# Four-layer graph network with residual layer norm over a dense adjacency

A Trainium2 kernel in Tile, and a series of changes to it. Each change is traced through the code, then its result is given.

The kernel works on 4096 nodes with 128 features, so `NT` is 32, `NB` is 8, and `chunk` streams the adjacency from HBM in blocks of 512 by 512. In `layer0`, VectorE turns each chunk into a bf16 mask, TensorE accumulates score sums into `pden` tiles and weighted features into `pacc` tiles, and `scores` turns the sums of a row block into `e`, `den` and the factor `xe` that scales `hw`. Blocks above the diagonal are summed later from kept chunks or in the second pass over `again`, and `finish` divides, adds the residual and normalizes. Tile inserts the semaphores from the order of the code, while `in_order` also chains the matmuls of the later part of `layer0` in code order. `bad` collects negative entries and scores out of range, and `flag` reports them; the later layers reuse the `state` tiles.

## The inputs

The reference program's inputs, by name, type and shape:

~~~text
x: float32 [4096, 128]
adj: float32 [4096, 4096]
L0_gnn_W: float32 [128, 128]
L0_gnn_a: float32 [256, 1]
L1_gnn_W0: float32 [3, 128, 256]
L1_gnn_b0: float32 [256]
L1_gnn_W1: float32 [3, 256, 128]
L1_gnn_b1: float32 [128]
L2_gnn_weight: float32 [128, 128]
L2_gnn_att_src: float32 [1, 4, 32]
L2_gnn_att_dst: float32 [1, 4, 32]
L2_gnn_bias: float32 [128]
L3_gnn_W_self: float32 [128, 128]
L3_gnn_W_neigh: float32 [128, 128]
~~~

## The kernel

This version passes the check below. Parts that the changes do not touch are left out, as marked.

~~~python
from collections import deque
from contextlib import ExitStack
import numpy as np
import concourse.bass as bass
import concourse.tile as tile
from concourse import mybir
from concourse.masks import make_identity
from concourse._compat import with_exitstack
F32 = mybir.dt.float32
BF16 = mybir.dt.bfloat16
I32 = mybir.dt.int32
AF = mybir.ActivationFunctionType
ALU = mybir.AluOpType
AX = mybir.AxisListType
PSUM = bass.MemoryType.PSUM
P = 128
IB = 512
TB = IB // P
WB = 2 * IB
OWN, OWN4 = 704, 576
LN_EPS = 1e-5
ALPHA = 0.2
E_MAX = 60.0
GAP = 64.0
@with_exitstack
def adj_resnorm_d4(ctx: ExitStack, tc: tile.TileContext, x_in, xT_in, adj, adjT, w0g, w0gT, a0, w1a, b1a,
                   w1b, b1b, w2, w2T, att_src, att_dst, b2, w3s, w3n, out):
    nc = tc.nc
    N, F = x_in.shape
    NT = N // P
    NB = N // IB
    NW = N // WB
    HID = w1a.shape[2]
    HH = HID // P
    H = att_src.shape[1]
    FO = F // H
    const = ctx.enter_context(tc.tile_pool(name="const", bufs=1))
    state = ctx.enter_context(tc.tile_pool(name="state", bufs=1))
    small = ctx.enter_context(tc.tile_pool(name="small", bufs=3))
    def load_const(src, shape, name):
        t = const.tile(shape, F32, name=name)
        nc.scalar.dma_start(t, src)
        return t
    x = state.tile([P, NT, F], F32, name="x")
    xT = state.tile([P, N], F32, name="xT")
    W0T = load_const(w0gT, [P, F], "W0T")
    A0 = load_const(a0, [P, 2], "A0")
    W0 = load_const(w0g, [P, F], "W0")
    for g in range(NB):
        nc.scalar.dma_start(xT[:, g * IB:(g + 1) * IB], xT_in[:, g * IB:(g + 1) * IB])
    B1A, B1B, W2 = [const.tile(shape, F32, name=name) for name, shape in (("B1A", [P, HH]), ("B1B", [P, 1]), ("W2", [P, F]))]
    ATS, ATD, B2R = [const.tile(shape, F32, name=name) for name, shape in (("ATS", [P, 1]), ("ATD", [P, 1]), ("B2R", [P, F]))]
    W2S = const.tile([P, F + H], F32, name="W2S")
    W3 = const.tile([P, 2, F], F32, name="W3")
    ident = const.tile([P, P], F32, name="ident")
    make_identity(nc, ident)
    eps = const.tile([P, 1], F32, name="eps")
    nc.vector.memset(eps, LN_EPS)
    ones = const.tile([P, 1], F32, name="ones")
    nc.vector.memset(ones, 1.0)
    rdeg = const.tile([P, NT], F32, name="rdeg")
    mv = const.tile([P, NT, 2], F32, name="mv")
    es = const.tile([P, NT, H], F32, name="es")
    cs = const.tile([P, NT, H], F32, name="cs")
    deg = const.tile([P, NT, NW + 1], F32, name="deg")
    flag = const.tile([1, 1], I32, name="flag")
    WD = const.tile([P, 96], F32, name="WD")
    selD = const.tile([96, H, P], BF16, name="selD")
    def later_inputs():
        for t, src in ((B1A, b1a), (B1B, b1b), (W2, w2), (ATS, att_src.rearrange("o h f -> (h f) o")),
                       (ATD, att_dst.rearrange("o h f -> (h f) o")), (B2R, b2.to_broadcast([P, F])), (W2S[:, 0:F], w2T),
                       (W3[:, 0, :], w3n), (W3[:, 1, :], w3s)):
            tc.keep_in_program_order(nc.sync.dma_start(t, src))
    def later_constants(psum, name):
        with tc.tile_pool(name="setup", bufs=1) as pool:
            att = pool.tile([P, 2, H], F32, name="att")
            nc.vector.memset(att, 0.0)
            for h in range(H):
                hp = slice(h * FO, (h + 1) * FO)
                for s, v in enumerate((ATS, ATD)):
                    tc.keep_in_program_order(nc.vector.tensor_copy(att[hp, s, h:h + 1], v[hp, :]))
            nc.vector.memset(WD, 0.0)
            pw = psum.tile([P, 2, H], F32, name=name)
            nc.tensor.matmul(pw, W2, att.rearrange("p s h -> p (s h)"), start=True, stop=True)
            nc.vector.tensor_copy(W2S[:, F:F + H], pw[:, 0, :])
            for part in range(3):
                nc.vector.tensor_copy(WD[:, 32 * part:32 * part + H], pw[:, 1, :])
            rows = pool.tile([96, H], F32, name="rows")
            nc.vector.tensor_reduce(rows, ident[0:96, :].rearrange("p (q c) -> p c q", q=4)[:, 0:H, 0:3], AX.X, ALU.add)
            nc.vector.tensor_copy(selD, rows[:, :, None].to_broadcast([96, H, P]))
            tc.keep_in_program_order(nc.vector.tensor_tensor(W3[:, 1, :], W3[:, 1, :], ident, ALU.add))
            mean = pool.tile([P, P], F32, name="mean")
            nc.vector.memset(mean, 1.0 / F)
            pw = psum.tile([P, 2 * F], F32, name=name)
            nc.tensor.matmul(pw, mean, W3.rearrange("p s f -> p (s f)"), start=True, stop=True)
            nc.vector.tensor_sub(W3.rearrange("p s f -> p (s f)"), W3.rearrange("p s f -> p (s f)"), pw)
    def chunk(pool, src, ib, c, name="chunk"):
        t = pool.tile([P, TB, IB], F32, name=name)
        nc.sync.dma_start(t, src[ib, c])
        return t
    def transpose4(pool, name, src):
        p = pool.tile([P, TB, P], F32, name=name)
        for k in range(TB):
            nc.tensor.transpose(p[:, k, :], src(k), ident)
        return p
    def stats(r, t):
        st = small.tile([P, 6], F32, name="st")
        nc.vector.bn_stats(st, r)
        nc.vector.bn_aggr(mv[:, t, :], st)
    def normalize(r, ts):
        s = small.tile([P, len(ts)], F32, name="rstd")
        nc.scalar.activation(s, mv[:, ts[0]:ts[-1] + 1, 1], AF.Sqrt, bias=eps)
        nc.vector.reciprocal(s, s)
        for k, t in enumerate(ts):
            nc.vector.tensor_scalar(r[:, k, :], r[:, k, :], mv[:, t, 0:1], s[:, k:k + 1],
                                    op0=ALU.subtract, op1=ALU.mult)
    def normalize_x(g, pool, name):
        normalize(x[:, g * TB:(g + 1) * TB, :], range(g * TB, (g + 1) * TB))
        p = transpose4(pool, name, lambda k: x[:, g * TB + k, :])
        nc.scalar.copy(xT[:, g * IB:(g + 1) * IB], p.rearrange("p k i -> p (k i)"))
    def layer0_general(ps_acc, ps_tr, ps_mm):
        nc.scalar.dma_start(xT, xT_in)
        nc.scalar.dma_start(x, x_in.rearrange("(t p) f -> p t f", p=P))
        with tc.tile_pool(name="g0", bufs=1) as l0:
            hw = state.tile([P, NT, F], F32, name="hw", tag="v")
            ep = l0.tile([P, N], F32, name="ep")
            em = l0.tile([P, N], F32, name="em")
            with tc.tile_pool(name="g0a", bufs=2) as l0a, tc.tile_pool(name="g0ld", bufs=4) as ld:
                u = l0a.tile([P, NT, 2], F32, name="u", bufs=1)
                for g in range(NB):
                    blk = slice(g * IB, (g + 1) * IB)
                    pT = ps_acc.tile([P, IB], F32, name="pacc")
                    nc.tensor.matmul(pT, W0, xT[:, blk], start=True, stop=True)
                    hwT = l0a.tile([P, IB], F32, name="hwT")
                    nc.scalar.copy(hwT, pT)
                    pn = ps_mm.tile([P, TB, F], F32, name="pmm")
                    for k in range(TB):
                        nc.tensor.matmul(pn[:, k, :], xT[:, g * IB + k * P:g * IB + (k + 1) * P], W0,
                                         start=True, stop=True)
                    nc.vector.tensor_copy(hw[:, g * TB:(g + 1) * TB, :], pn)
                    pu = ps_tr.tile([P, TB, 2], F32, name="ptr")
                    for k in range(TB):
                        nc.tensor.matmul(pu[:, k, :], hwT[:, k * P:(k + 1) * P], A0, start=True, stop=True)
                    nc.vector.tensor_copy(u[:, g * TB:(g + 1) * TB, :], pu)
                up = l0a.tile([P, NT, 2, 3], BF16, name="up", bufs=1)
                un = l0a.tile([P, NT, 2, 3], BF16, name="un", bufs=1)
# ... lines 147 to 152 left out
                sel = l0a.tile([6, 2, P], F32, name="sel", bufs=1)
                nc.vector.memset(sel, 0.0)
                nc.vector.memset(sel[0:3, 0, :], 1.0)
                nc.vector.tensor_scalar(sel[:, 1, :], sel[:, 0, :], -1.0, 1.0, op0=ALU.mult, op1=ALU.add)
                for ib in range(NB):
                    pe = ps_acc.tile([6, IB], F32, name="pacc")
                    for c in range(NB):
                        a = chunk(ld, adjT, ib, c)
                        pos = l0a.tile([P, TB, IB], BF16, name="pos")
                        neg = l0a.tile([P, TB, IB], BF16, name="neg")
# ... lines 163 to 170 left out
                    parts = l0a.tile([6, IB], F32, name="parts")
                    nc.scalar.copy(parts, pe)
                    for s, e in ((0, ep), (1, em)):
                        pb = ps_mm.tile([P, IB], F32, name="pmm")
# ... lines 175 to 178 left out
                lo = l0a.tile([P, 2], F32, name="lo", bufs=1)
# ... lines 180 to 184 left out
            with tc.tile_pool(name="g0r", bufs=2) as l0r:
                for t in range(NT):
                    a = l0r.tile([P, N], F32, name="arow")
                    nc.sync.dma_start(a.rearrange("p (w i) -> p w i", w=NW), adj[:, t // 2, :, t % 2, :].rearrange("w p i -> p w i"))
                    s = l0r.tile([P, N], F32, name="s")
                    m = small.tile([P, 1], F32, name="m")
                    mq = small.tile([P, 4], F32, name="mq")
                    nc.vector.scalar_tensor_tensor(s, a, 0.0, ep, op0=ALU.is_gt, op1=ALU.mult)
                    for h in range(4):
                        q = slice(h * N // 4, (h + 1) * N // 4)
                        sn = l0r.tile([P, N // 4], F32, name="sn")
                        nc.vector.scalar_tensor_tensor(sn, a[:, q], 0.0, em[:, q], op0=ALU.is_lt, op1=ALU.mult)
                        nc.vector.tensor_tensor_reduce(s[:, q], s[:, q], sn, 1.0, 0.0, ALU.add, ALU.max,
                                                       accum_out=mq[:, h:h + 1])
                    nc.vector.tensor_reduce(m, mq, AX.X, ALU.max)
                    nc.vector.tensor_scalar_mul(m, m, -1.0)
                    z = small.tile([P, 1], F32, name="zr")
# ... lines 202 to 204 left out
                    gT = l0r.tile([P, NT, P], F32, name="gT", bufs=1)
                    po = ps_acc.tile([P, F], F32, name="pacc")
# ... lines 207 to 209 left out
                    for jt in range(NT):
                        nc.tensor.matmul(po, gT[:, jt, :], hw[:, jt, :], start=jt == 0, stop=jt == NT - 1)
                    nc.vector.scalar_tensor_tensor(x[:, t, :], po, z, x[:, t, :], op0=ALU.mult, op1=ALU.add)
                    stats(x[:, t, :], t)
            for g in range(NB):
                normalize_x(g, ps_tr, "ptr")
    def layer0(ld, ps_acc, ps_tr, ps_mm):
        with tc.tile_pool(name="l0", bufs=1) as l0, tc.tile_pool(name="l0w", bufs=2) as l0w, \
                tc.tile_pool(name="l0k", bufs=3) as l0k, \
                tc.tile_pool(name="ps_den", bufs=2, space=PSUM) as ps_den:
            hw = state.tile([P, NT, F], F32, name="hw", tag="v")
            numT = state.tile([P, N], F32, name="numT", tag="yn")
            edges = xT
            u = l0.tile([P, NT, 2], F32, name="u")
            both = l0.tile([P, NT, 32], BF16, name="both")
            xp = l0.tile([P, NT, 32], BF16, name="xp")
            e = l0.tile([P, NT], F32, name="e")
            xe = l0.tile([P, NT], F32, name="xe")
            den = l0.tile([P, NT], F32, name="den")
            bad = l0.tile([P, NB * NB + 2], F32, name="bad")
            sel = l0.tile([P, 2], F32, name="sel")
            nc.vector.memset(both, 0.0)
            nc.vector.memset(xp, 0.0)
            for col in range(2):
                nc.vector.tensor_reduce(sel[:, col:col + 1],
                                        ident.rearrange("p (q c) -> p q c", q=4)[:, :, 3 * col:3 * col + 3],
                                        AX.XY, ALU.add)
            def split3(dst, col, v):
                for part in range(3):
                    nc.vector.tensor_copy(dst[:, :, col + part], v)
                    if part < 2:
                        nc.vector.tensor_sub(v, v, dst[:, :, col + part])
            def masks(a, pinned=False):
                pos = l0w.tile([P, TB, IB], BF16, name="pos", bufs=5)
                r = nc.vector.tensor_scalar(pos, a, 0.0, None, op0=ALU.is_gt)
                if pinned:
                    tc.keep_in_program_order(r)
                return pos
            nought = l0.tile([P, P], BF16, name="nought")
            nc.vector.memset(nought, 0.0)
            def keep_busy(moving, n):
                idle = ps_tr.tile([P, IB], F32, name="ptr")
                for k in range(n):
                    nc.tensor.matmul(idle, nought, moving(k), start=True, stop=True)
            keep_busy(lambda k: xp.rearrange("p t c -> p (t c)")[:, 0:IB], 28)
            WA = l0.tile([P, F + 4], F32, name="WA")
            nc.vector.memset(WA[:, F + 2:F + 4], 0.0)
            pw = ps_mm.tile([P, 2], F32, name="pmm")
            nc.tensor.matmul(pw, W0T, A0, start=True, stop=True)
            nc.vector.tensor_copy(WA[:, 0:F], W0)
            nc.vector.tensor_copy(WA[:, F:F + 2], pw)
            begun = []
            for g in range(NB):
                for half in range(2):
                    two = slice(g * TB + 2 * half, g * TB + 2 * half + 2)
                    pn = ps_mm.tile([P, 2, F + 4], F32, name="pmm")
                    for k in range(2):
                        t = g * TB + 2 * half + k
                        nc.tensor.matmul(pn[:, k, :], xT[:, t * P:(t + 1) * P], WA, start=True, stop=True)
                    nc.vector.tensor_copy(u[:, two, :], pn[:, :, F:F + 2])
                    nc.vector.tensor_copy(hw[:, two, :], pn[:, :, 0:F])
                if g % 2:
                    a = chunk(ld, adjT, 0, 3 + g // 2)
                    begun.append((a, masks(a, True)))
                if g % 4 == 3:
                    half = slice((g - 3) * TB, (g + 1) * TB)
                    split3(both[:, half, :], 0, u[:, half, 0])
            def count_bad(a, n):
                junk = l0w.tile([P, TB, IB], mybir.dt.float8e4, name="junk", bufs=1)
                nc.scalar.activation(junk, a, AF.Relu, scale=-1.0, accum_out=bad[:, n:n + 1], saturate=False)
            ordered = []
            def in_order(r):
                if ordered:
                    if ordered[-1] is not None:
                        tc.add_manual_dep(r.ins, ordered[-1].ins.name, mybir.DependencyInfo(
                            mybir.DependencyClass.NoSync, mybir.DependencyReason.DATA), reason="in_order")
                    ordered.append(r)
            def edge_sums(pe, pos, j, wgt, first, last):
                for k in range(TB):
                    in_order(nc.tensor.matmul(pe[32 * k:32 * k + 32, :], wgt[:, j * TB + k, :], pos[:, k, :],
                                              start=first, stop=last))
            def columns(parts):
                pc = ps_tr.tile([P, TB, 2], F32, name="ptr")
                for k in range(TB):
                    in_order(nc.tensor.matmul(pc[:, k, :], parts[:, k * P:(k + 1) * P], sel, start=True, stop=True))
                return pc
            def product(p, j, a, first, last):
                for k in range(TB):
                    in_order(nc.tensor.matmul(p, hw[:, j * TB + k, :], a[:, k, :], start=first and k == 0,
                                              stop=last and k == TB - 1))
            def diagonal_sums(i, p, pe, a, pos):
                edge_sums(pe, pos, i, xp, True, True)
                nc.scalar.copy(edges[:, i * IB:(i + 1) * IB], pe)
            def diagonal_product(i, p, pe, a, pos):
                product(p, i, a, i == 0, True)
                nc.scalar.copy(numT[:, i * IB:(i + 1) * IB], p)
            def add(i, p, pe):
                for acc, part in ((numT, p), (edges, pe)):
                    blk = acc[:, i * IB:(i + 1) * IB]
                    nc.vector.tensor_add(blk, part, blk)
            def above_sums(i, kept):
                pe = ps_mm.tile([P, IB], F32, name="pmm")
                for n, (j, a) in enumerate(kept):
                    edge_sums(pe, masks(a), j, xp, n == 0, n == len(kept) - 1)
                blk = edges[:, i * IB:(i + 1) * IB]
                nc.vector.tensor_add(blk, pe, blk)
            def above_products(i, kept):
                p = ps_acc.tile([P, IB], F32, name="pacc")
                for n, (j, a) in enumerate(kept):
                    product(p, j, a, n == 0, n == len(kept) - 1)
                blk = numT[:, i * IB:(i + 1) * IB]
                nc.vector.tensor_add(blk, p, blk)
            def scores(i, pe):
                tb = slice(i * TB, (i + 1) * TB)
                parts = l0w.tile([P, IB], F32, name="parts", bufs=1)
                (nc.vector.tensor_copy if i < 4 else nc.scalar.copy)(parts, pe)
                sums = columns(parts)
                nc.vector.tensor_copy(e[:, tb], sums[:, :, 0])
                nc.vector.tensor_copy(den[:, tb], sums[:, :, 1])
                nc.vector.scalar_tensor_tensor(e[:, tb], e[:, tb], ALPHA, e[:, tb], op0=ALU.mult, op1=ALU.max)
                nc.vector.tensor_scalar(xe[:, tb], e[:, tb], -E_MAX, E_MAX, op0=ALU.max, op1=ALU.min)
                nc.scalar.activation(xe[:, tb], xe[:, tb], AF.Exp)
                nc.vector.tensor_mul(hw[:, tb, :], hw[:, tb, :], xe[:, tb][:, :, None].to_broadcast([P, TB, F]))
                split3(xp[:, tb, :], 3, xe[:, tb])
                nc.vector.tensor_copy(both[:, tb, 3:6], xp[:, tb, 3:6])
            rest = None
            kept = {}
            for i in range(3):
                p = None
                pe = ps_den.tile([P, IB], F32, name="pden")
                order = [*range(i + 3, NB), *range(i - 1), i + 1, i + 2, *range(max(i - 1, 0), i + 1)]
                kept[i], known = [], []
                for n, j in enumerate(order):
# ... lines 343 to 355 left out
                    count_bad(a, i * NB + n)
                    if n == 1 and rest:
                        diagonal_product(*rest)
                        diagonal_sums(*rest)
                    if n == 2 and i == 2:
                        above_sums(0, kept[0][:1])
                        above_products(0, kept[0][:1])
                    if j <= i and p is None and n > 0:
                        p = ps_acc.tile([P, IB], F32, name="pacc")
                    if j < i:
                        known.append((j, a))
                    while n > 0 and known:
                        j, a = known.pop(0)
                        product(p, j, a, j == 0, False)
                scores(i, pe)
                rest = (i, p, pe, own, pos)
            kept[0] = kept[0][1:]
            waiting = []
            ordered.append(None)
            for i in range(3, NB):
                if i == 4:
# ... lines 377 to 379 left out
                pe = ps_den.tile([P, IB], F32, name="pden")
                p = None
                def sums_of(i, j, pe, first, last, pool=None, name="chunk"):
                    a = chunk(pool or ld, adjT, i, j, name)
                    pos = masks(a)
                    edge_sums(pe, pos, j, both, first, last)
                    count_bad(a, i * NB + j)
                    return j, a, pos
# ... lines 388 to 391 left out
                for g, group in enumerate(groups):
                    if g == 0 and waiting:
                        for n, j in enumerate(waiting):
                            kept[i - 1].append(sums_of(i - 1, j, rest[2], False, n == len(waiting) - 1, l0k, f"keep{j - i + 1}")[:2])
                    got = [sums_of(i, j, pe, j == first[0], last_sums and j == i) for j in group]
                    if g == 1:
                        diagonal_sums(*rest)
                        above_sums(i - 3, kept[i - 3])
                        diagonal_product(*rest)
                    if g == 0:
                        p = ps_acc.tile([P, IB], F32, name="pacc")
                    for n, (j, a, pos) in enumerate(got):
                        if j < i:
                            product(p, j, a, j == 0, False)
                        if g == 0 and n == 0 and waiting:
                            scores(i - 1, rest[2])
                        if g == 1 and n == 0:
                            above_products(i - 3, kept.pop(i - 3))
                    if g == 2:
                        rest = (i, p, pe, got[-1][1], got[-1][2])
                waiting = list(range(i + 1, min(i + 3, NB)))
                if i == 5:
                    later_inputs()
                if i == 7:
                    later_constants(ps_mm, "pmm")
            def finish(i):
                tb = slice(i * TB, (i + 1) * TB)
                nc.vector.tensor_add(den[:, tb], columns(edges[:, i * IB:(i + 1) * IB])[:, :, 1], den[:, tb])
                z = small.tile([P, TB], F32, name="z")
                nc.vector.tensor_scalar_max(z, den[:, tb], 1e-27)
                nc.vector.reciprocal(z, z)
                nc.vector.scalar_tensor_tensor(z, den[:, tb], 0.0, z, op0=ALU.is_gt, op1=ALU.mult)
                q = transpose4(ps_tr, "ptr", lambda k: numT[:, (i * TB + k) * P:(i * TB + k + 1) * P])
                for k in range(TB):
                    t = i * TB + k
                    nc.vector.scalar_tensor_tensor(x[:, t, :], q[:, k, :], z[:, k:k + 1], x[:, t, :],
                                                   op0=ALU.mult, op1=ALU.add)
                    stats(x[:, t, :], t)
                normalize_x(i, ps_tr, "ptr")
# ... lines 431 to 433 left out
            for g in range(0, len(again), 3):
                got = []
                for i, j in again[g:g + 3]:
                    a = chunk(ld, adjT, i, j)
                    if j == i + 3:
                        rows[i] = ps_den.tile([P, IB], F32, name="pden"), None
                    edge_sums(rows[i][0], masks(a), j, xp, j == i + 3, j == NB - 1)
                    got.append((i, j, a))
                if g == 3:
                    diagonal_sums(*rest)
                if g in (6, 9):
                    above_sums(NB - 5 + g // 3, kept[NB - 5 + g // 3])
                for i, j, a in got:
                    if j == i + 3:
                        rows[i] = rows[i][0], ps_acc.tile([P, IB], F32, name="pacc")
                    product(rows[i][1], j, a, j == i + 3, j == NB - 1)
                    if j == 3:
                        scores(NB - 1, rest[2])
# ... lines 452 to 457 left out
                if g == 3:
                    diagonal_product(*rest)
                    todo.append(NB - 1)
                if g in (6, 9):
# ... lines 462 to 466 left out
            last = NB * NB
            nc.vector.tensor_reduce(bad[:, last:last + 1], e, AX.X, ALU.max)
            nc.vector.tensor_scalar(bad[:, last:last + 1], bad[:, last:last + 1], E_MAX, None, op0=ALU.is_gt)
            nc.vector.tensor_reduce(bad[:, last + 1:last + 2], e, AX.X, ALU.min)
            nc.vector.tensor_scalar(bad[:, last + 1:last + 2], bad[:, last + 1:last + 2], -E_MAX, None, op0=ALU.is_lt)
            total = small.tile([P, 2], F32, name="total")
            nc.vector.tensor_reduce(total[:, 0:1], bad, AX.X, ALU.add)
            nc.vector.tensor_scalar(total[:, 1:2], total[:, 0:1], 0.0, None, op0=ALU.not_equal)
            pb = ps_mm.tile([1, 2], F32, name="pmm")
            nc.tensor.matmul(pb, ones, total, start=True, stop=True)
            nc.vector.tensor_copy(flag, pb[:, 1:2])
        return finished
    def network(usual):
        with ExitStack() as whole:
            enter = lambda **kw: whole.enter_context(tc.tile_pool(reuse_waits="tile", **kw))
            with ExitStack() as first, ExitStack() as l1h_pool:
                ps_acc, ps_tr, ps_mm = [first.enter_context(tc.tile_pool(name=n, bufs=2, space=PSUM, reuse_waits="tile"))
# ... lines 484 to 490 left out
                dv = state.tile([96, N], BF16, name="dv")
                l1w = l1h_pool.enter_context(tc.tile_pool(name="l1w", bufs=2, reuse_waits="tile"))
                l1h = l1h_pool.enter_context(tc.tile_pool(name="l1h", bufs=1, reuse_waits="tile"))
                W1A = l1h.tile([P, 3, HID], F32, name="W1A")
                nc.scalar.dma_start(W1A, w1a.rearrange("k p f -> p k f"))
                W1B = l1h.tile([P, 3 * HH, F], F32, name="W1B")
                nc.scalar.dma_start(W1B, w1b.rearrange("k (h p) f -> p (k h) f", p=P))
                def elu(dst, p, bias):
                    r = l1w.tile([P, IB], F32, name="elu_r")
                    n = l1w.tile([P, IB], F32, name="elu_n")
                    nc.scalar.activation(r, p, AF.Relu, bias=bias)
                    nc.vector.tensor_scalar(n, p, bias, 0.0, op0=ALU.add, op1=ALU.min)
                    nc.scalar.activation(n, n, AF.Exp)
                    nc.vector.scalar_tensor_tensor(dst, n, -1.0, r, op0=ALU.add, op1=ALU.add)
                def propagate(stationary, order=range(NB), beside=None):
                    for ib in range(NB):
                        p = ps_acc.tile([P, IB], F32, name="pacc")
                        for n, c in enumerate(order):
                            a = chunk(ld, adjT, ib, c)
                            for k in range(TB):
                                nc.tensor.matmul(p, stationary(c * TB + k), a[:, k, :], start=n == 0 and k == 0,
                                                 stop=n == NB - 1 and k == TB - 1)
                            if beside and n == 0:
                                beside(p, ib)
                        yield ib, slice(ib * IB, (ib + 1) * IB), p
                t1 = state.tile([P, NT, F], F32, name="t1", tag="yn")
                t1T = l1h.tile([P, N], F32, name="t1T")
                hT = l1h.tile([P, HH, N], F32, name="hT")
                wd = l1h.tile([P, HH, F], F32, name="wd")
                nc.vector.tensor_sub(wd, W1B[:, 0:HH, :], W1B[:, 2 * HH:3 * HH, :])
                w2x = l1h.tile([P, HH, F], F32, name="w2x")
                nc.vector.tensor_scalar_mul(w2x, W1B[:, 2 * HH:3 * HH, :], 2.0)
                for ib, blk, p in propagate(lambda jt: x[:, jt, :], finished):
                    nc.scalar.copy(t1T[:, blk], p)
                    q = transpose4(ps_tr, "ptr", lambda k: t1T[:, (ib * TB + k) * P:(ib * TB + k + 1) * P])
                    nc.vector.tensor_copy(t1[:, ib * TB:(ib + 1) * TB, :], q)
                v = state.tile([P, NT, F], F32, name="v")
                for ib, blk, p in propagate(lambda jt: t1[:, jt, :]):
                    t2T = l1w.tile([P, IB], F32, name="t2T")
                    nc.vector.scalar_tensor_tensor(t2T, p, 2.0, xT[:, blk], op0=ALU.mult, op1=ALU.subtract)
                    for hh in range(HH):
                        ph = ps_mm.tile([P, IB], F32, name="pmm")
                        for k, r in enumerate((xT[:, blk], t1T[:, blk], t2T)):
                            nc.tensor.matmul(ph, W1A[:, k, hh * P:(hh + 1) * P], r, start=k == 0, stop=k == 2)
                        elu(hT[:, hh, blk], ph, B1A[:, hh:hh + 1])
                    q = ps_tr.tile([P, TB, F], F32, name="ptr")
                    for k in range(TB):
                        for hh in range(HH):
                            nc.tensor.matmul(q[:, k, :], hT[:, hh, (ib * TB + k) * P:(ib * TB + k + 1) * P],
                                             w2x[:, hh, :], start=hh == 0, stop=hh == HH - 1)
                    nc.vector.tensor_copy(v[:, ib * TB:(ib + 1) * TB, :], q)
                w = state.tile([P, NT, F], F32, name="w", tag="yn")
                h0T = xT
                def times_w1(p, ib):
                    for hh in range(HH):
                        nc.tensor.matmul(p, W1B[:, HH + hh, :], hT[:, hh, ib * IB:(ib + 1) * IB], start=False, stop=False)
                for ib, blk, p in propagate(lambda jt: v[:, jt, :], beside=times_w1):
                    lvT = l1w.tile([P, IB], F32, name="t2T")
# ... lines 549 to 551 left out
                    ph = ps_mm.tile([P, IB], F32, name="pmm")
                    for hh in range(HH):
                        nc.tensor.matmul(ph, wd[:, hh, :], hT[:, hh, blk], start=hh == 0, stop=hh == HH - 1)
                    nc.scalar.copy(h0T[:, blk], ph)
            ps_nd = enter(name="ps_nd", bufs=1, space=PSUM)
# ... lines 557 to 559 left out
            hc = state.tile([P, NT, H, FO], F32, name="hc", tag="v")
            y = xT.rearrange("p (t f) -> p t f", f=F)
            first_sums = ExitStack()
            ps_first = first_sums.enter_context(tc.tile_pool(name="ps_first", bufs=1, space=PSUM, reuse_waits="tile"))
            l2w = enter(name="l2w", bufs=1)
            def block_end(ib, p):
                blk = slice(ib * IB, (ib + 1) * IB)
                tb = slice(ib * TB, (ib + 1) * TB)
                oT = l2w.tile([P, IB], F32, name="oT", tag="z")
                rn = l2w.tile([P, 2, IB], F32, name="rn", tag="nd")
# ... lines 570 to 581 left out
                s = small.tile([P, TB], F32, name="rstd")
                m = small.tile([P, TB], F32, name="mean")
# ... lines 584 to 595 left out
                for half in range(2):
                    two = slice(ib * TB + 2 * half, ib * TB + 2 * half + 2)
                    pn = ps_x.tile([P, 2, F + H], F32, name="px")
# ... lines 599 to 609 left out
            def block_targets(ib):
                blk = slice(ib * IB, (ib + 1) * IB)
                pd = ps_x.tile([96, IB], F32, name="px")
# ... lines 613 to 622 left out
            def weights(nt, head, den):
                return cs[:, nt, head:head + 1].to_broadcast([P, FO]) if den else hc[:, nt, head, :]
            class Pass:
                def __init__(self, blocks, heads):
                    self.blocks, self.heads = blocks, heads
                    self.parts = [(h, b) for h in heads for b in blocks]
                    self.wide = len(blocks) == 2
                    self.mp, self.half = blocks[0] // 2, blocks[0] % 2
                    self.D, self.made = None, 0
                    self.sums = ps_nd
                def load(self, nt):
                    if self.wide:
                        if nt % 2 == 0:
                            self.a2 = ld.tile([P, 2, WB], F32, name="chunk")
                            nc.sync.dma_start(self.a2, adj[self.mp, nt // 2])
                        a = self.a2[:, nt % 2, :]
                        ap = ps_a[nt % len(ps_a)].tile([P, WB], F32, name="a")
                    else:
                        if nt % 4 == 0:
                            self.a2 = ld.tile([P, 2, WB], F32, name="chunk").rearrange("p r (t i) -> p r t i", t=2)
                            for r in range(2):
                                nc.sync.dma_start(self.a2[:, r], adj[self.mp, nt // 2 + r, :, :, self.half * IB:(self.half + 1) * IB])
                        if nt % 2 == 0:
                            self.ap2 = ps_a[nt // 2 % 2].tile([P, WB], F32, name="a").rearrange("p (t i) -> p t i", t=2)
# ... lines 647 to 653 left out
                def targets(self, parts=range(4)):
                    if self.D is None:
                        self.D = l2w.tile([P, 4, IB], F32, name="D", bufs=2)
                    size = 2 if self is passes[2] else 1
                    for some in (parts[i:i + size] for i in range(0, len(parts), size)):
                        ds = []
                        for q, (pool, name) in zip(some, ((ps_x, "px"), (ps_p, "pp"))):
                            head, block = self.parts[q]
                            ds.append(pool.tile([P, IB], F32, name=name))
# ... lines 663 to 667 left out
                def step(self, nt, a, ap):
                    assert self.made == 4
                    tau = l2w.tile([P, 4, IB], F32, name="tau", bufs=4)
                    tau2 = l2w.tile([P, 4, IB], F32, name="tau2", bufs=4)
# ... lines 672 to 690 left out
                def product(self, is_den, nt, r):
                    if nt == 0 and is_den:
                        self.den = self.sums.tile([P, IB], F32, name="den")
                    elif nt == 0:
                        self.num = self.sums.tile([P, IB], F32, name="num")
                    acc = self.den if is_den else self.num
                    for q, (head, _) in enumerate(self.parts):
                        nc.tensor.matmul(acc[32 * q:32 * q + 32, :], weights(nt, head, is_den), r[:, q, :],
                                         start=nt == 0, stop=nt == NT - 1)
                    if nt == NT - 1:
                        if is_den:
                            self.nd = (acc3[:, 0:WB].rearrange("p (q i) -> p q i", q=2) if self is passes[1]
                                       else l2w.tile([P, 2, IB], F32, name="nd"))
                        nc.scalar.copy(self.nd[:, int(is_den), :], acc)
                def finish(self):
                    more = (ps_p, "pp") if self in passes[0:2] else (ps_nd, "den") if self is passes[-1] else None
                    turn = lambda pool, name, i: transpose4(pool, name, lambda k: self.nd[:, i, k * P:(k + 1) * P])
                    q = turn(ps_x, "px", 1)
                    if more:
                        qn = turn(*more, 0)
                    yield
                    rd = small.tile([P, TB, 4], F32, name="rd")
                    nc.vector.reciprocal(rd, q.rearrange("p k (g f) -> p k g f", f=FO)[:, :, :, 0])
                    if not more:
                        qn = turn(ps_x, "px", 0)
                        yield
                    z = l2w.tile([P, TB, 4, FO], F32, name="z")
                    nc.vector.tensor_mul(z.rearrange("p k q f -> p (k q) f"), qn.rearrange("p k (g f) -> p (k g) f", f=FO),
                                         rd.rearrange("p k g -> p (k g)")[:, :, None].to_broadcast([P, TB * 4, FO]))
                    n, f = len(self.blocks), slice(self.heads[0] * FO, (self.heads[-1] + 1) * FO)
                    for i, b in enumerate(self.blocks):
                        xb = x[:, b * TB:(b + 1) * TB, f].rearrange("p k (h f) -> p k h f", f=FO)
                        eng = nc.vector if self is passes[-1] else nc.gpsimd
                        eng.tensor_tensor(xb, z.rearrange("p k (h b) f -> p k h b f", b=n)[:, :, :, i, :], xb, ALU.add)
                    yield
            def layer3_blocks(blocks):
                yield
                s = small.tile([P, 2 * TB], F32, name="rstd2")
                for j, b in enumerate(blocks):
                    q = transpose4(ps_x, "px", lambda k: x[:, b * TB + k, :])
                    yield
                    xb = l2w.tile([P, TB, P], F32, name="xb", tag="z")
# ... lines 733 to 740 left out
                    for half in range(2):
                        pool, name = ((ps_nd, "den") if final else (ps_p, "pp") if blocks[0] == 0 else (ps_x, "px"))
                        q = (pool if half else ps_x).tile([P, 2, 2, F], F32, name=name if half else "px")
# ... lines 744 to 759 left out
            def layer3_product(blocks):
                first, last = blocks[0] == 0, blocks[-1] == NB - 1
                done = None
                for ib in range(NB):
                    parts = 2 if last and ib == NB - 1 else 1
                    n = IB // parts
                    for lo in range(0, IB, n):
                        blk = slice(ib * IB + lo, ib * IB + lo + n)
                        p = (ps_nd.tile([P, n], F32, name="num") if last and (ib + lo // n) % 2 else
                             ps_p.tile([P, n], F32, name="pp"))
# ... lines 770 to 789 left out
            def layer3_out(ts):
                q = ps_x.tile([P, len(ts), P], F32, name="px")
                o = l2w.tile([P, len(ts), F], F32, name="o", tag="tau", bufs=4)
# ... lines 793 to 798 left out
                s = small.tile([P, len(ts)], F32, name="rstd")
                m = small.tile([P, len(ts)], F32, name="mean")
# ... lines 801 to 811 left out
            acc3 = state.tile([P, N], F32, name="acc3", tag="yn")
            with tc.manual_schedule(engines={mybir.EngineType.PE, mybir.EngineType.DVE, mybir.EngineType.Activation,
# ... lines 814 to 825 left out
                def one(queue):
                    while queue:
                        r = next(queue[0], None)
                        if r is not None or queue[0].gi_frame is not None:
                            return r
                        queue.popleft()
                    return True
                def start_product(blocks):
                    pieces.append(layer3_product(blocks))
                    return
                    yield
                def load():
                    nonlocal ahead
                    if todo and todo[0][0] is not passes[1]:
                        ahead = todo[0][0].load(todo[0][1])
                def step():
                    this, nt = todo.popleft()
                    assert nt // TB in ended
                    tau, tau2 = this.step(nt, *ahead)
                    behind.append((this, nt, tau, tau2))
                    if nt == NT - 1 and this is passes[0]:
                        chains.append(passes[2].targets())
# ... lines 848 to 862 left out
                def products():
                    if len(behind) > 2:
                        this, nt, _, tau2 = behind.popleft()
                        num(this, nt, tau2)
                    this, nt, tau, tau2 = behind.popleft()
                    this.product(True, nt, tau)
                    num(this, nt, tau2)
                    this, nt, tau, _ = behind[0]
                    this.product(True, nt, tau)
                for ib in range(NB):
                    early = ib == 1
                    p = ps_nd.tile([P, IB], F32, name="num") if early else ps_p.tile([P, IB], F32, name="pp")
# ... lines 875 to 940 left out
def kernel(x, adj, L0_gnn_W, L0_gnn_a, L1_gnn_W0, L1_gnn_b0, L1_gnn_W1, L1_gnn_b1, L2_gnn_weight,
# ... lines 942 to 945 left out
    def blocks(v, rows, cols):
        return v.reshape(v.shape[0] // rows, rows // P, P, v.shape[1] // cols, cols).transpose(3, 0, 2, 1, 4)
# ... lines 948 to 957 left out
    for name, value in host.items():
        v = np.ascontiguousarray(value)
        arrays[f"in_{name}"] = v
        args.append(nc.dram_tensor(f"in_{name}", v.shape, mybir.dt.from_np(v.dtype), kind="ExternalInput").ap())
    args.append(nc.dram_tensor("out_0", x.shape, mybir.dt.from_np(x.dtype), kind="ExternalOutput").ap())
# ... lines 963 to 967 left out
~~~

## The check

Each version is built for the chip and then run in the instruction-level simulator with its race detector on. The run must end, and the outputs must be finite and agree with the reference within bounds. A version can fail by a data race (a PSUM bank conflict among them), a semaphore race, a deadlock, NaN or inf, wrong values, a read of memory that it has not written, or a refusal by the build. The simulator fills memory that was never written with NaN and refuses most reads of bytes that still belong to an earlier tile. Tile gives a tile its slot at its first write; tiles of one tag take their slots in the order in which the code first writes them, while other ready work may be reordered; a deadlock over slots is found when the kernel is built.

## Change 1, to the kernel above

~~~diff
--- before.py
+++ after.py
@@ -393,6 +393,7 @@
                     if g == 0 and waiting:
                         for n, j in enumerate(waiting):
                             kept[i - 1].append(sums_of(i - 1, j, rest[2], False, n == len(waiting) - 1, l0k, f"keep{j - i + 1}")[:2])
+                        scores(i - 1, rest[2])
                     got = [sums_of(i, j, pe, j == first[0], last_sums and j == i) for j in group]
                     if g == 1:
                         diagonal_sums(*rest)
~~~

The change adds a call of `scores(i - 1, rest[2])` after the `waiting` blocks are summed and keeps the existing call after the first `product` of group 0. Two things are to be checked: whether `rest[2]` holds the complete sums of block `i - 1` at every call that reads it, and whether each block of `hw` is multiplied by `xe` exactly once before `product` uses it.

`sums_of(i - 1, j, rest[2], False, n == len(waiting) - 1, ...)` issues the last sums into `rest[2]`, and both calls of `scores` stand behind it. The next writer of that tile is `diagonal_sums(*rest)` under `g == 1`, while both calls stand under `g == 0`. Both calls copy the same complete sums to `parts`, so `e`, `den`, `xp` and `both` receive the same values twice.

`scores` also holds `nc.vector.tensor_mul(hw[:, tb, :], hw[:, tb, :], xe[:, tb][:, :, None].to_broadcast([P, TB, F]))`, which updates `hw` in place. `xe` is rebuilt from `e` at each call, so the second call applies the whole factor again. `waiting` is non-empty for i = 4 to 7. Blocks 3 to 6 of `hw` therefore carry the factor squared, and blocks 0, 1, 2 and 7 carry it once.

Every later `product` or `diagonal_product` on these blocks sums them into the numerator, while `den` is summed from `xp` and `both` with the factor once. `finish` multiplies by `z`, the reciprocal of `den`, so rows with edges into blocks 3 to 6 get wrong weights.

Verdict: it gives wrong values.

Result: the version gave wrong values.

~~~text
output 0 (4096, 128): relative error 3.874e-01 (under 2e-2 is asked for); farthest at (1165, 24): -1.365931510925293 for 1.6670581102371216
~~~

## Change 2, to the kernel above

~~~diff
--- before.py
+++ after.py
@@ -291,7 +291,7 @@
             def columns(parts):
                 pc = ps_tr.tile([P, TB, 2], F32, name="ptr")
                 for k in range(TB):
-                    in_order(nc.tensor.matmul(pc[:, k, :], parts[:, k * P:(k + 1) * P], sel, start=True, stop=True))
+                    nc.tensor.matmul(pc[:, k, :], parts[:, k * P:(k + 1) * P], sel, start=True, stop=True)
                 return pc
             def product(p, j, a, first, last):
                 for k in range(TB):
@@ -393,6 +393,7 @@
                     if g == 0 and waiting:
                         for n, j in enumerate(waiting):
                             kept[i - 1].append(sums_of(i - 1, j, rest[2], False, n == len(waiting) - 1, l0k, f"keep{j - i + 1}")[:2])
+                        scores(i - 1, rest[2])
                     got = [sums_of(i, j, pe, j == first[0], last_sums and j == i) for j in group]
                     if g == 1:
                         diagonal_sums(*rest)
@@ -403,8 +404,6 @@
                     for n, (j, a, pos) in enumerate(got):
                         if j < i:
                             product(p, j, a, j == 0, False)
-                        if g == 0 and n == 0 and waiting:
-                            scores(i - 1, rest[2])
                         if g == 1 and n == 0:
                             above_products(i - 3, kept.pop(i - 3))
                     if g == 2:
@@ -414,6 +413,12 @@
                     later_inputs()
                 if i == 7:
                     later_constants(ps_mm, "pmm")
+            scores(NB - 1, rest[2])
+            last = NB * NB
+            nc.vector.tensor_reduce(bad[:, last:last + 1], e, AX.X, ALU.max)
+            nc.vector.tensor_scalar(bad[:, last:last + 1], bad[:, last:last + 1], E_MAX, None, op0=ALU.is_gt)
+            nc.vector.tensor_reduce(bad[:, last + 1:last + 2], e, AX.X, ALU.min)
+            nc.vector.tensor_scalar(bad[:, last + 1:last + 2], bad[:, last + 1:last + 2], -E_MAX, None, op0=ALU.is_lt)
             def finish(i):
                 tb = slice(i * TB, (i + 1) * TB)
                 nc.vector.tensor_add(den[:, tb], columns(edges[:, i * IB:(i + 1) * IB])[:, :, 1], den[:, tb])
@@ -447,8 +452,6 @@
                     if j == i + 3:
                         rows[i] = rows[i][0], ps_acc.tile([P, IB], F32, name="pacc")
                     product(rows[i][1], j, a, j == i + 3, j == NB - 1)
-                    if j == 3:
-                        scores(NB - 1, rest[2])
                     if j == NB - 1:
                         add(i, rows[i][1], rows[i][0])
                         todo.append(i)
@@ -464,11 +467,6 @@
             for i in todo:
                 finish(i)
                 finished.append(i)
-            last = NB * NB
-            nc.vector.tensor_reduce(bad[:, last:last + 1], e, AX.X, ALU.max)
-            nc.vector.tensor_scalar(bad[:, last:last + 1], bad[:, last:last + 1], E_MAX, None, op0=ALU.is_gt)
-            nc.vector.tensor_reduce(bad[:, last + 1:last + 2], e, AX.X, ALU.min)
-            nc.vector.tensor_scalar(bad[:, last + 1:last + 2], bad[:, last + 1:last + 2], -E_MAX, None, op0=ALU.is_lt)
             total = small.tile([P, 2], F32, name="total")
             nc.vector.tensor_reduce(total[:, 0:1], bad, AX.X, ALU.add)
             nc.vector.tensor_scalar(total[:, 1:2], total[:, 0:1], 0.0, None, op0=ALU.not_equal)
~~~

The change calls `scores` earlier for each block from 3 on, runs the range test on `e` before `finish` is defined, and takes the matmuls of `columns` out of `in_order`. Two things are to be checked: whether every block of `e` is written before the moved reductions read it, and whether the `ptr`, `parts` and `pden` slots can still be released in the new order.

`e` has 32 columns, four per block. `scores(i, pe)` in the first loop writes blocks 0 to 2. `waiting` is [4, 5], [5, 6], [6, 7] and [7] on entry to i = 4 to 7, so the new call writes blocks 3 to 6, each after the last `sums_of` into `rest[2]`. `scores(NB - 1, rest[2])` writes block 7; `waiting` is empty by then, so row 7 has no sums outstanding. All 32 columns precede the reductions in the code, and `finish` changes `den`, never `e`.

A `ptr` tile from `columns` is read by two `tensor_copy` calls in the same `scores`. The single `parts` slot is last read by those matmuls. Of the two `pden` slots, the `pe` of each row from 2 to 6 is last read by the copy in `diagonal_sums` at `g == 1` of the next i, before the tile that takes its slot; for row 7 only the read in `scores` comes forward. The unchained matmuls wait for `parts`, or for `edges` in `finish`, and for a `ptr` slot, all settled by earlier code. The moves add no wait that points forward, so no circle closes. Writing `both` earlier could matter only if group 0 held block i - 1, and then the printed kernel, which passes, would leave that block out of `den`. The same holds for `xp` and block 7 in the second pass.

Verdict: it passes the check.

Result: the version passed the check.

## Change 3, on top of change 2

~~~diff
--- before.py
+++ after.py
@@ -48,10 +48,17 @@
     W0 = load_const(w0g, [P, F], "W0")
     for g in range(NB):
         nc.scalar.dma_start(xT[:, g * IB:(g + 1) * IB], xT_in[:, g * IB:(g + 1) * IB])
-    B1A, B1B, W2 = [const.tile(shape, F32, name=name) for name, shape in (("B1A", [P, HH]), ("B1B", [P, 1]), ("W2", [P, F]))]
-    ATS, ATD, B2R = [const.tile(shape, F32, name=name) for name, shape in (("ATS", [P, 1]), ("ATD", [P, 1]), ("B2R", [P, F]))]
+    B1A = load_const(b1a, [P, HH], "B1A")
+    B1B = load_const(b1b, [P, 1], "B1B")
+    W2 = load_const(w2, [P, F], "W2")
+    ATS = load_const(att_src.rearrange("o h f -> (h f) o"), [P, 1], "ATS")
+    ATD = load_const(att_dst.rearrange("o h f -> (h f) o"), [P, 1], "ATD")
+    B2R = load_const(b2.to_broadcast([P, F]), [P, F], "B2R")
     W2S = const.tile([P, F + H], F32, name="W2S")
+    nc.scalar.dma_start(W2S[:, 0:F], w2T)
     W3 = const.tile([P, 2, F], F32, name="W3")
+    nc.scalar.dma_start(W3[:, 0, :], w3n)
+    nc.scalar.dma_start(W3[:, 1, :], w3s)
     ident = const.tile([P, P], F32, name="ident")
     make_identity(nc, ident)
     eps = const.tile([P, 1], F32, name="eps")
~~~

The change loads the later layers' constants at the start on the scalar queue, while `later_inputs` still loads the same tiles on the sync queue. Two things are to be checked: whether both loads of each tile bring the same bytes in an order that Tile enforces, and whether `later_constants` modifies `W3` and `W2S` only after the last load into them.

The head now loads `B1A`, `B1B`, `W2`, `ATS`, `ATD`, `B2R`, `W2S[:, 0:F]` and both halves of `W3`. `later_inputs`, called at `i == 5`, lists the same nine destinations with the same sources, down to `w3n` for `W3[:, 0, :]` and `w3s` for `W3[:, 1, :]`. The Trainium skill's page "DMA: Bandwidth & Descriptors" says that a queue does not order two DMAs and that the completion semaphore does. Tile tracks write after write, so each sync load waits for the scalar load of its tile. Both bring the same bytes, and no printed line reads these tiles between them.

`later_constants` is called at `i == 7`, after the sync loads in the code. It writes `W2S[:, F:F + H]`, which no load touches. It adds `ident` to `W3[:, 1, :]` and then subtracts `pw` from all of `W3` in place. Both instructions read what the sync loads wrote, so Tile holds them behind those loads, and no load of either queue follows. The tiles lie in `const` under distinct names, one slot each, so the early loads wait for no slot.

Verdict: it passes the check.

Result: the version passed the check.

## Change 4, on top of change 3

~~~diff
--- before.py
+++ after.py
@@ -298,7 +298,7 @@
             def columns(parts):
                 pc = ps_tr.tile([P, TB, 2], F32, name="ptr")
                 for k in range(TB):
-                    nc.tensor.matmul(pc[:, k, :], parts[:, k * P:(k + 1) * P], sel, start=True, stop=True)
+                    in_order(nc.tensor.matmul(pc[:, k, :], parts[:, k * P:(k + 1) * P], sel, start=True, stop=True))
                 return pc
             def product(p, j, a, first, last):
                 for k in range(TB):
@@ -400,7 +400,6 @@
                     if g == 0 and waiting:
                         for n, j in enumerate(waiting):
                             kept[i - 1].append(sums_of(i - 1, j, rest[2], False, n == len(waiting) - 1, l0k, f"keep{j - i + 1}")[:2])
-                        scores(i - 1, rest[2])
                     got = [sums_of(i, j, pe, j == first[0], last_sums and j == i) for j in group]
                     if g == 1:
                         diagonal_sums(*rest)
@@ -411,6 +410,8 @@
                     for n, (j, a, pos) in enumerate(got):
                         if j < i:
                             product(p, j, a, j == 0, False)
+                        if g == 0 and n == 0 and waiting:
+                            scores(i - 1, rest[2])
                         if g == 1 and n == 0:
                             above_products(i - 3, kept.pop(i - 3))
                     if g == 2:
@@ -420,12 +421,6 @@
                     later_inputs()
                 if i == 7:
                     later_constants(ps_mm, "pmm")
-            scores(NB - 1, rest[2])
-            last = NB * NB
-            nc.vector.tensor_reduce(bad[:, last:last + 1], e, AX.X, ALU.max)
-            nc.vector.tensor_scalar(bad[:, last:last + 1], bad[:, last:last + 1], E_MAX, None, op0=ALU.is_gt)
-            nc.vector.tensor_reduce(bad[:, last + 1:last + 2], e, AX.X, ALU.min)
-            nc.vector.tensor_scalar(bad[:, last + 1:last + 2], bad[:, last + 1:last + 2], -E_MAX, None, op0=ALU.is_lt)
             def finish(i):
                 tb = slice(i * TB, (i + 1) * TB)
                 nc.vector.tensor_add(den[:, tb], columns(edges[:, i * IB:(i + 1) * IB])[:, :, 1], den[:, tb])
@@ -459,6 +454,8 @@
                     if j == i + 3:
                         rows[i] = rows[i][0], ps_acc.tile([P, IB], F32, name="pacc")
                     product(rows[i][1], j, a, j == i + 3, j == NB - 1)
+                    if j == 3:
+                        scores(NB - 1, rest[2])
                     if j == NB - 1:
                         add(i, rows[i][1], rows[i][0])
                         todo.append(i)
@@ -474,6 +471,11 @@
             for i in todo:
                 finish(i)
                 finished.append(i)
+            last = NB * NB
+            nc.vector.tensor_reduce(bad[:, last:last + 1], e, AX.X, ALU.max)
+            nc.vector.tensor_scalar(bad[:, last:last + 1], bad[:, last:last + 1], E_MAX, None, op0=ALU.is_gt)
+            nc.vector.tensor_reduce(bad[:, last + 1:last + 2], e, AX.X, ALU.min)
+            nc.vector.tensor_scalar(bad[:, last + 1:last + 2], bad[:, last + 1:last + 2], -E_MAX, None, op0=ALU.is_lt)
             total = small.tile([P, 2], F32, name="total")
             nc.vector.tensor_reduce(total[:, 0:1], bad, AX.X, ALU.add)
             nc.vector.tensor_scalar(total[:, 1:2], total[:, 0:1], 0.0, None, op0=ALU.not_equal)
~~~

The change puts the matmuls of `columns` back under `in_order`, returns the `scores` calls to their places after a `product`, and moves the range test behind the `finish` loop. Two things are to be checked: whether the `in_order` chain agrees with the order in which `ptr` and `pden` slots are freed, and whether no `product` reads a block of `hw` before `scores` has scaled it.

`in_order` ties each matmul to the one before it in the code, and those of `columns` join again. In the main loop they wait for `parts`, copied from `rest[2]`, whose `edge_sums` stand earlier in the chain, and for one of two `ptr` slots, whose older tiles are read, if at all, inside the call that wrote them. In the main loop a `pden` tile is last read by the copy in `diagonal_sums` at `g == 1` of the next i, ahead of the tile that takes its slot. There, chain and slot waits both point backwards.

`p` gets `start` only at `j == 0`, so the one product of row i ahead of `scores(i - 1, rest[2])` reads block 0, which the first loop scaled. Block i - 1 is read by later products, behind the `tensor_mul`. In the second pass `scores(NB - 1, rest[2])` stands at `j == 3`, and the range test follows it. `layer0` now has, line for line, the text of the printed kernel. Only the early loads differ, and they fill `const` tiles without touching `ptr`, `pden` or `hw`.

Verdict: it passes the check.

Result: the version passed the check.

## Change 5, to the kernel above

~~~diff
--- before.py
+++ after.py
@@ -414,6 +414,11 @@
                     later_inputs()
                 if i == 7:
                     later_constants(ps_mm, "pmm")
+            last = NB * NB
+            nc.vector.tensor_reduce(bad[:, last:last + 1], e, AX.X, ALU.max)
+            nc.vector.tensor_scalar(bad[:, last:last + 1], bad[:, last:last + 1], E_MAX, None, op0=ALU.is_gt)
+            nc.vector.tensor_reduce(bad[:, last + 1:last + 2], e, AX.X, ALU.min)
+            nc.vector.tensor_scalar(bad[:, last + 1:last + 2], bad[:, last + 1:last + 2], -E_MAX, None, op0=ALU.is_lt)
             def finish(i):
                 tb = slice(i * TB, (i + 1) * TB)
                 nc.vector.tensor_add(den[:, tb], columns(edges[:, i * IB:(i + 1) * IB])[:, :, 1], den[:, tb])
~~~

The change adds a copy of the range test on `e` between the main loop and `finish`, and keeps the test that follows the `finish` loop. Two things are to be checked: whether the last two columns of `bad` hold the test of the final `e` when `total` is reduced, and whether all `NT` columns of `e` are written when the added reductions read them.

The added lines write columns 64 and 65 of `bad`, since `last` is `NB * NB`. The same five lines stand again after the `finish` loop and write both columns anew, and `nc.vector.tensor_reduce(total[:, 0:1], bad, AX.X, ALU.add)` comes after them. Tile keeps the two writes in code order, so `total` would see the test of the final `e`.

`e` is written only by `scores`, four columns per call. The first loop calls it for blocks 0 to 2, and the loop from 3 calls it for i - 1 = 3 to 6. Block 7 has its call, `scores(NB - 1, rest[2])`, under `if j == 3` in the loop over `again`, after the added lines. Tile treats that later write as one that must follow the read. The added `nc.vector.tensor_reduce(bad[:, last:last + 1], e, AX.X, ALU.max)` therefore reads 32 columns of which 28 to 31 are not yet written, and the simulator refuses it. Even if the read went through, the second test would overwrite both results, so the output would not be harmed.

Verdict: it reads memory that it has not written, or goes out of bounds.

Result: the version read memory that it had not written, or went out of bounds.

~~~text
RuntimeError: Attempt to read data for sbuf tensor e_134 (id: 35) accessed memory that's partially uninitialized
~~~

## Change 6, to the kernel above

~~~diff
--- before.py
+++ after.py
@@ -403,8 +403,6 @@
                     for n, (j, a, pos) in enumerate(got):
                         if j < i:
                             product(p, j, a, j == 0, False)
-                        if g == 0 and n == 0 and waiting:
-                            scores(i - 1, rest[2])
                         if g == 1 and n == 0:
                             above_products(i - 3, kept.pop(i - 3))
                     if g == 2:
~~~

The change removes the call `scores(i - 1, rest[2])` that followed the first `product` of group 0 in the loop over `i` from 3. Two things are to be checked: whether every block of `e`, `den`, `xp` and `both` is still written before it is read, and whether every block of `hw` still carries its factor `xe` when `product` reads it.

`scores` alone gives `e` and `den` their first values, four columns per block. The first loop calls it for blocks 0 to 2, and the `again` loop, under `if j == 3`, for block 7. The removed call ran for i = 4 to 7 and alone wrote blocks 3 to 6. Columns 12 to 27 of `e` and `den` stay unwritten; `xp` and `both` stay readable through their `memset`.

`nc.vector.tensor_reduce(bad[:, last:last + 1], e, AX.X, ALU.max)` reads all 32 columns, 16 of them unwritten. Its remaining writers are blocks 0, 1, 2 and 7, so it is ready once `scores(NB - 1, rest[2])` has run. `finish` reads the gap in `den` too, but for blocks 5 and 6 it needs `edges` from `above_sums` at g = 6 and 9, and for 3 and 4 the `add` at `j == NB - 1`. Ready work may be reordered, so the reduction on `e` can be met while those are pending.

The removed call also held the `tensor_mul` on `hw`, so blocks 3 to 6 enter `product` unscaled. That second fault shows only in outputs, which are compared after the run.

Verdict: it reads memory that it has not written, or goes out of bounds.

Result: the version read memory that it had not written, or went out of bounds.

~~~text
RuntimeError: Attempt to read data for sbuf tensor e_134 (id: 35) accessed memory that's partially uninitialized
~~~

## Change 7, to the kernel above

~~~diff
--- before.py
+++ after.py
@@ -464,11 +464,6 @@
             for i in todo:
                 finish(i)
                 finished.append(i)
-            last = NB * NB
-            nc.vector.tensor_reduce(bad[:, last:last + 1], e, AX.X, ALU.max)
-            nc.vector.tensor_scalar(bad[:, last:last + 1], bad[:, last:last + 1], E_MAX, None, op0=ALU.is_gt)
-            nc.vector.tensor_reduce(bad[:, last + 1:last + 2], e, AX.X, ALU.min)
-            nc.vector.tensor_scalar(bad[:, last + 1:last + 2], bad[:, last + 1:last + 2], -E_MAX, None, op0=ALU.is_lt)
             total = small.tile([P, 2], F32, name="total")
             nc.vector.tensor_reduce(total[:, 0:1], bad, AX.X, ALU.add)
             nc.vector.tensor_scalar(total[:, 1:2], total[:, 0:1], 0.0, None, op0=ALU.not_equal)
~~~

The change removes the five lines after the `finish` loop that compare the maximum and minimum of `e` with `E_MAX` and `-E_MAX` and write the last two columns of `bad`. Two things are to be checked: whether every column of `bad` is written before the `tensor_reduce` into `total` reads it, and whether `flag` still reports what the choice of path after `layer0` depends on.

`bad` is allocated as `[P, NB * NB + 2]`, which is 66 columns, and no printed line sets the whole tile. `count_bad` writes one column per call through `accum_out=bad[:, n:n + 1]`. Its arguments are `i * NB + n` for i = 0 to 2, at most 23, and `i * NB + j` for i = 3 to 7, at most 63. Columns 64 and 65 were written only by the removed lines, with `last = NB * NB`. The reduction that follows, `nc.vector.tensor_reduce(total[:, 0:1], bad, AX.X, ALU.add)`, reads all 66 columns along the free axis. Two of them hold no written value, and the simulator refuses the read there.

`flag` is the second column of `total`, `not_equal` to 0.0, summed over partitions by the matmul with `ones`. Without the removed lines no term depends on `e`. `scores` clamps `xe` at `-E_MAX` and `E_MAX` before `AF.Exp`, so a clamped score would go unreported. Even if the read went through, whatever bytes columns 64 and 65 held would decide part of `flag`. This second fault comes later, since `flag` is built from the `total` whose reduction already stops.

Verdict: it reads memory that it has not written, or goes out of bounds.

Result: the version read memory that it had not written, or went out of bounds.

~~~text
RuntimeError: Attempt to read data for sbuf tensor bad_137 (id: 38) accessed memory that's partially uninitialized
~~~
